# A change to a kernel

A Trainium2 kernel in raw Bass. Each change is traced through the code before it is run; then its result is given, and at the end why.

## The inputs

From the reference program:

~~~python
kernel_name = 'mk_gnn_ffn_d2_gnn_r16_1f9b7b'
~~~

The reference program's inputs, by name, type and shape:

~~~text
x: float32 [625, 768]
src: int32 [10000]
dst: int32 [10000]
edge_type_34: int32 [10000]
L0_gnn_W1: float32 [768, 768]
L0_gnn_a_src1: float32 [8, 96]
L0_gnn_a_dst1: float32 [8, 96]
L0_gnn_b1: float32 [768]
L0_gnn_W2: float32 [768, 768]
L0_gnn_a_src2: float32 [1, 768]
L0_gnn_a_dst2: float32 [1, 768]
L0_gnn_b2: float32 [768]
L0_ffn_router_w: float32 [8, 768]
L0_ffn_w1: float32 [8, 768, 192]
L0_ffn_b1: float32 [8, 192]
L0_ffn_w2: float32 [8, 192, 768]
L0_ffn_b2: float32 [8, 768]
L1_gnn_W_rel: float32 [34, 768, 768]
L1_gnn_W_root: float32 [768, 768]
L1_gnn_b_rgcn: float32 [768]
L1_gnn_W_gcn: float32 [768, 768]
L1_gnn_b_gcn: float32 [768]
L1_ffn_router_w: float32 [8, 768]
L1_ffn_probe_w: float32 [24, 768]
L1_ffn_router_emb: float32 [8, 24]
L1_ffn_fatigue: float32 [8]
L1_ffn_energy: float32 [8]
L1_ffn_w_fast1: float32 [8, 768, 192]
L1_ffn_w_slow1: float32 [8, 768, 192]
L1_ffn_h_fast1: float32 [8, 768, 192]
L1_ffn_m_gate1: float32 [8]
L1_ffn_b1: float32 [8, 192]
L1_ffn_w_fast2: float32 [8, 192, 768]
L1_ffn_w_slow2: float32 [8, 192, 768]
L1_ffn_h_fast2: float32 [8, 192, 768]
L1_ffn_m_gate2: float32 [8]
L1_ffn_b2: float32 [8, 768]
~~~

## The kernel

This version passes the check below. Parts that the changes do not touch are left out, as marked.

~~~python
import concourse.bass as bass
from concourse import mybir
import itertools
from contextlib import ExitStack, contextmanager
FP32, FP16, BF16, I32 = (mybir.dt.float32, mybir.dt.float16, mybir.dt.bfloat16, mybir.dt.int32)
ALU = mybir.AluOpType
ACT = mybir.ActivationFunctionType
AX = mybir.AxisListType
N, C = 625, 768
E_EDGES = 10000
P, NT = 125, 5
PP = P + 1
KC = C // 128
HC = C // 2
EP, EJ = 125, 80
REL = 34
W_SCALE = 64.0
T1 = REL + E_EDGES // 128
T1 += T1 % 2
UN = 4
TURNS = T1 // UN
GROUP = 3
assert (TURNS - 1) % GROUP == 0
HOTS = 8
PREFIX_AT = 24
NEG = -1.0e30
HALF = 313
# ... lines 28 to 34 stand in the diff
EARLY_CUTS = 4
FTILES = (2 * N + EXP * 127) // 128
class Tally:
    def __init__(self, sem):
        self.sem, self.base, self.n = sem, 0, 0
    def value(self):
        return self.base + self.n
    def up(self, ins, k=1):
        ins.then_inc(self.sem, k)
        self.n += k
        return ins
    @contextmanager
    def loop(self, i, per, times, first=0):
        start = self.n - first * per
        self.base, self.n = i * per + start, 0
        yield
        assert self.n == per, (self.n, per)
        self.base, self.n = 0, start + per * times
def chain(eng, tally):
    def link(ins):
        tally.up(ins)
        eng.wait_ge(tally.sem, tally.value())
    return link
def bc(ap, shape):
    return ap.to_broadcast(shape)
class Core:
    def __init__(self, nc, ctx, ins, out):
        self.nc, self.ctx, self.ins, self.out = nc, ctx, ins, out
        self.sems = []
        self.dve_chain = Tally(self.sem("dve_chain"))
        self.act_chain = Tally(self.sem("act_chain"))
        self.pool_chain = Tally(self.sem("pool_chain"))
        self.sems = []
    def sem(self, name):
        handle = self.nc.alloc_semaphore(name)
        self.sems.append(handle)
        return handle
# ... lines 72 to 75 left out
    def sb(self, name, shape, dt, ctx=None):
        return (ctx or self.ctx).enter_context(self.nc.sbuf_tensor(name, shape, dt))
    def pb(self, name, shape, dt=FP32, ctx=None):
        return (ctx or self.ctx).enter_context(self.nc.psum_tensor(name, shape, dt))
def edge_phase(K):
    nc, ins = K.nc, K.ins
    with ExitStack() as ctx:
        sb = lambda n, s, d: K.sb(n, s, d, ctx)
# ... lines 84 to 100 left out
        S = sb("S", [EP, 2, GJ], FP32)
# ... lines 102 to 104 left out
        before = sb("before", [EP, 2, REL], FP32)
# ... lines 106 to 119 left out
        s = {n: K.sem("e_" + n) for n in (
# ... lines 121 to 123 left out
        with ExitStack() as pctx:
            acc = K.pb("acc", [128, 8, 512], FP32, pctx)
            REST = N - 512
# ... lines 127 to 133 left out
            def _(eng):
# ... lines 135 to 140 left out
                eng.dma_start(K.acc_dram[0][N:N + 128, :].rearrange("p (h c) -> p h c", h=2), bc(nothing, [128, 2, HC])).then_inc(s["sums_zeroed"], 16)
                eng.dma_start(K.acc_dram[1].rearrange("(p a) (h c) -> p (a h) c", p=128, h=2), bc(nothing, [128, 12, HC])).then_inc(s["sums_zeroed"], 16)
# ... lines 143 to 148 left out
            def _(eng):
                ready = s["consts_ready"]
                eng.sem_inc(s["hots_free"], HOTS)
                eng.iota(iota_n[:, :], pattern=[[1, N]], base=0, channel_multiplier=0, allow_small_or_imprecise_dtypes=True).then_inc(ready, 1)
                eng.memset(zero16[:, :], 0.0).then_inc(ready, 1)
                eng.memset(zero[:, :], 0.0).then_inc(ready, 1)
                eng.iota(iota_g[:, :], pattern=[[1, REL]], base=0, channel_multiplier=0, allow_small_or_imprecise_dtypes=True).then_inc(ready, 1)
                eng.iota(iota_t[:, :], pattern=[[1, T1]], base=0, channel_multiplier=0, allow_small_or_imprecise_dtypes=True).then_inc(ready, 1)
                eng.iota(lane[:, :], pattern=[[0, 1]], base=N, channel_multiplier=1, allow_small_or_imprecise_dtypes=True).then_inc(ready, 1)
# ... lines 158 to 163 left out
                eng.affine_select(out=tri[:, :], in_=tri[:, :], compare_op=ALU.is_gt, fill=0.0, base=0,
                                  pattern=[[1, EP]], channel_multiplier=-1).then_inc(ready, 1)
                eng.affine_select(out=K.ident[:, :], in_=K.ident[:, :], compare_op=ALU.not_equal, fill=1.0, base=0,
                                  pattern=[[1, 128]], channel_multiplier=-1).then_inc(ready, 1)
                eng.affine_select(out=K.below[:, :], in_=K.below[:, :], compare_op=ALU.is_gt, fill=0.0, base=0,
                                  pattern=[[-1, 128]], channel_multiplier=1).then_inc(ready, 1)
# ... lines 170 to 174 left out
            def _(eng):
# ... lines 176 to 211 left out
                eng.tensor_tensor(rowcnt[:, :, 1:REL], last[:, :, 1:REL], last[:, :, 0:REL - 1], ALU.subtract).then_inc(s["rowcnt_ready"], 1)
# ... lines 213 to 291 left out
                a, cols = count_piece(NT - 1, 1)
# ... lines 293 to 301 left out
            def _(eng):
# ... lines 303 to 316 left out
                for i in range(NT):
                    for piece in range(2 if i < NT - 1 else 1):
                        a, cols = count_piece(i, piece)
# ... lines 320 to 324 left out
            def _(eng):
# ... lines 326 to 331 left out
                def column(j, u):
                    eng.wait_ge(s["hots_s_ready"], j + 1)
                    eng.wait_ge(s["hots_d_ready"], j + 1)
                    if isinstance(j, int):
                        onehot = R[:, :].rearrange("p (g j) -> p g j", j=EJ)[:, :, j]
                    else:
                        onehot = R[:, :].rearrange("p (g j) -> p g j", j=EJ)[:, :, bass.ds(j, 1)].rearrange("p g a -> p (g a)")
                    for t in range(NT):
                        tile = slice(t * P, (t + 1) * P)
                        at = REST + t * REL
                        eng.matmul(acc[0:P, 6, at:at + REL], oh_d[:, u, tile], onehot, start=False, stop=False, **kw)
                        for piece in range(2):
                            a, cols = count_piece(t, piece)
                            last = eng.matmul(a, oh_s[:, u, tile], oh_d[:, u, cols], start=False, stop=False, **kw)
                    last.then_inc(s["hots_free"], 1)
# ... lines 347 to 360 left out
                for i in range(NT):
                    if i >= 2:
                        eng.wait_ge(s["ct_stored"], i - 1)
                    for k in range(NT):
                        flat = acc[0:P, 2 * (i % 2):2 + 2 * (i % 2), :].rearrange("p b n -> p (b n)")
                        lo, hi = k * P, (k + 1) * P
# ... lines 367 to 376 left out
        eng.indirect_dma_start(out=K.slot_dram, out_offset=bass.IndirectOffsetOnAxis(ap=K.table["rowi"][:, j:j + 1], axis=0),
                               in_=K.table["record"][:, j, :], in_offset=None).then_inc(done, 16)
def turn_tables(K, eng, loaded, turned_ps):
    eng.wait_ge(loaded, 16)
    for a in range(2):
        for b in range(2):
            at = (a * 2 + b) * T1
            last = eng.transpose(turned_ps[:, at:at + T1], K.table["tables"][:, a, :, b], K.ident[0:T1, 0:T1])
    return last
def slot_columns(K, eng, link, turned, turned_ps, ready):
    slots, none, tmp, relf, lane = (K.table[n] for n in ("slots", "none", "tmp", "relf", "lane"))
    link(eng.memset(K.slot_idx[:, T1:T1 + AHEAD, 0], 0))
    link(eng.memset(K.slot_idx[:, T1:T1 + AHEAD, 1], 2 * N))
    link(eng.memset(K.dst_col[:, T1:T1 + AHEAD, :], -1.0))
    link(eng.memset(K.dst16[:, T1:T1 + AHEAD], -1.0))
    link(eng.memset(K.row_base[:, T1:T1 + AHEAD], 0.0))
    link(eng.memset(K.row_move[:, T1:T1 + AHEAD], 0.0))
    eng.wait_ge(turned, 1)
    link(eng.tensor_copy(slots[:, :, :, :].rearrange("p a b t -> p (a b t)"), turned_ps))
    link(eng.tensor_scalar(none[:, :, :], slots[:, :, 0, :], 0.0, None, ALU.is_equal))
    link(eng.tensor_scalar(K.slot_idx[:, 0:T1, 0], slots[:, 0, 0, :], 1.0, 0.0, ALU.subtract, ALU.max))
    link(eng.scalar_tensor_tensor(tmp[:, :], none[:, 1, :], 2.0 * N, slots[:, 1, 0, :], ALU.mult, ALU.add))
    link(eng.tensor_scalar(K.slot_idx[:, 0:T1, 1], tmp[:, :], 1.0, None, ALU.subtract))
    link(eng.tensor_scalar(K.dst_col[:, 0:T1, 0], slots[:, 0, 1, :], 1.0, None, ALU.subtract))
    link(eng.scalar_tensor_tensor(tmp[:, :], none[:, 1, :], -1.0, slots[:, 1, 1, :], ALU.mult, ALU.add))
    link(eng.tensor_scalar(K.dst_col[:, 0:T1, 1], tmp[:, :], 1.0, None, ALU.subtract))
    link(eng.tensor_copy(K.dst16[:, 0:T1], K.dst_col[:, 0:T1, 0]))
    link(eng.tensor_scalar(tmp[:, :], none[:, 0, :], lane[:, :], None, ALU.mult))
    link(eng.tensor_tensor(tmp[:, :], tmp[:, :], none[:, 0, :], ALU.add))
    link(eng.tensor_tensor(K.row_base[:, 0:T1], K.dst_col[:, 0:T1, 0], tmp[:, :], ALU.add))
    link(eng.tensor_scalar(K.row_move[:, 0:T1], K.row_base[:, 0:T1], -1.0, lane[:, :], ALU.mult, ALU.add))
    link(eng.tensor_scalar(tmp[:, :], K.dst_col[:, 0:T1, 0], 0.0, float(REL), ALU.max, ALU.mult))
    link(eng.tensor_tensor(tmp[:, :], tmp[:, :], relf[:, :], ALU.add))
    eng.tensor_copy(K.slot_pair[:, :], tmp[:, :]).then_inc(ready, 1)
def gather_inverse_counts(K, eng, done, start, end):
    for t in range(start, end):
        eng.indirect_dma_start(out=K.slot_inv[:, t:t + 1], out_offset=None, in_=K.qinv_dram,
                               in_offset=bass.IndirectOffsetOnAxis(ap=K.slot_pair[:, t:t + 1], axis=0)).then_inc(done, 16)
    eng.wait_ge(done, 16 * (end - start))
def measure(K, eng, i):
    for h in range(2):
        last = eng.bn_stats(K.stats[:, i, h, :], K.x[:, i, h * HC:(h + 1) * HC])
    return last
class Transposed:
    def __init__(self, K, name, src, xT, parts, psum, norm=None, halves=None):
        self.K, self.src, self.xT, self.parts, self.psum, self.norm, self.halves = K, src, xT, parts, psum, norm, halves
        self.s = {n: K.sem(name + "_" + n) for n in ("var_ready", "sd_ready", "rows_ready", "hi_ready", "lo_ready", "transposed", "copied_even", "copied_odd")}
# ... lines 424 to 438 left out
    def vector(self, eng):
        K, s = self.K, self.s
        link = chain(eng, K.dve_chain)
# ... lines 442 to 458 left out
        def normalise(i):
            eng.tensor_scalar(self.src[:, i, :], K.x[:, i, :], self.mv[:, i, 0:1], self.sd[:, i:i + 1], ALU.subtract, ALU.mult
                              ).then_inc(s["rows_ready"], 1)
# ... lines 462 to 464 left out
        for i in range(NT):
# ... lines 466 to 468 left out
            eng.tensor_tensor(self.parts[:, i, 1, :], self.src[:, i, :], self.parts[:, i, 0, :], ALU.subtract).then_inc(s["lo_ready"], 1)
            if i >= 2 and i % 2 == 0:
                self._copy(eng, i - 1)
    def scalar(self, eng, beside=None):
        K, s = self.K, self.s
# ... lines 474 to 476 left out
        for i in range(NT):
# ... lines 478 to 481 left out
            eng.activation(self.parts[:, i, 0, :], self.src[:, i, :], ACT.Copy).then_inc(s["hi_ready"], 1)
# ... lines 483 to 488 left out
        K, s = self.K, self.s
# ... lines 490 to 501 left out
class Weights:
    def __init__(self, K, name, dram, stage, parts, group=2):
        self.K, self.dram, self.stage, self.parts = K, dram, stage, parts
        self.chunks, self.group = stage.shape[1], group
        self.loads = (self.chunks + group - 1) // group
        self.s_loaded = [K.sem(name + "_loaded%d" % n) for n in range(self.loads)]
        self.s_hi, self.s_lo = K.sem(name + "_hi_ready"), K.sem(name + "_lo_ready")
# ... lines 509 to 517 left out
    def scalar(self, eng, first=0, end=None):
        for k in range(first, end or self.chunks):
            self.loaded(eng, k)
            eng.activation(self.parts[:, 0, k, :], self.stage[:, k, :], ACT.Copy, scale=W_SCALE).then_inc(self.s_hi, 1)
    def vector(self, eng, first=0, end=None):
        for k in range(first, end or self.chunks):
            eng.wait_ge(self.s_hi, k + 1)
            eng.scalar_tensor_tensor(self.parts[:, 1, k, :], self.stage[:, k, :], W_SCALE, self.parts[:, 0, k, :],
                                     ALU.mult, ALU.subtract).then_inc(self.s_lo, 1)
# ... lines 527 to 529 left out
    ins = None
# ... lines 531 to 537 left out
def project_tiles(eng, psum, xT, W, waits, done, free=None, free_base=0):
# ... lines 539 to 552 left out
def gat_project(K, name, B, src, norm, w, a_src, a_dst, heads, ch, h_sb):
    nc = K.nc
    with ExitStack() as ctx:
        psum = K.pb(name + "_ps", [128, 8, 512], FP32, ctx)
# ... lines 557 to 559 left out
        W = Weights(K, name + "_w", rows_view(w), B["stage"], B["wparts"])
        s = {n: K.sem(name + "_" + n) for n in ("a_loaded", "projected", "h_ready", "ones_ready", "inverse_gathered", "tabled")}
        a_bc = B["a_bc"]
        block = ctx.enter_context(nc.Block())
        @block.sync
        def _(eng):
            W.sync(eng)
            for n, a in enumerate((a_src, a_dst)):
                eng.dma_start(a_bc[:, n, :], a.rearrange("h c -> (h c)").partition_broadcast(P)).then_inc(s["a_loaded"], 16)
            if heads > 1:
                eng.wait_ge(s["tabled"], 16 * (EJ - TABLED_FIRST))
                eng.dma_start(K.table["tables"][:, :, :, :].rearrange("t a l b -> t a (l b)"),
                              K.slot_dram.rearrange("(a t l) b -> t a (l b)", a=2, l=128)).then_inc(K.s_table_loaded, 16)
            eng.wait_ge(s["a_loaded"], 32)
        @block.gpsimd
        def _(eng):
            for i in range(NT):
                last = eng.memset(h_sb[:, i, :, ch:ch + 1], 1.0)
            last.then_inc(s["ones_ready"], 1)
            eng.wait_ge(s["ones_ready"], 1)
# ... lines 580 to 586 stand in the diff
            T.vector(eng)
            W.vector(eng)
            eng.wait_ge(s["a_loaded"], 32)
            for i in range(NT):
                eng.wait_ge(s["h_ready"], i + 1)
                for n, al in enumerate((B["al_s"], B["al_d"])):
                    prod = B["prod"][:, n, :].rearrange("p (h c) -> p h c", c=ch)
                    link(eng.tensor_tensor(prod, h_sb[:, i, :, 0:ch], a_bc[:, n, :].rearrange("p (h c) -> p h c", c=ch), ALU.mult))
                    link(eng.tensor_reduce(al[:, 0:heads, i], prod, AX.X, ALU.add))
        @block.scalar
        def _(eng):
            T.scalar(eng)
            W.scalar(eng)
            for i in range(NT):
                eng.wait_ge(s["projected"], i + 1)
                for b in range(2):
                    if heads == 1:
                        out, ps = h_sb[:, i, 0, b * HC:(b + 1) * HC], pO[i % 2][0:P, b, 0:HC]
                    else:
                        hb = heads // 2
                        out = h_sb[:, i, b * hb:(b + 1) * hb, 0:ch]
                        ps = pO[i % 2][0:P, b, 0:HC].rearrange("p (h c) -> p h c", c=ch)
                    last = eng.activation(out, ps, ACT.Copy, scale=1.0 / W_SCALE)
                last.then_inc(s["h_ready"], 1)
        @block.tensor
        def _(eng):
# ... lines 613 to 623 stand in the diff
        eng.dma_start(small["b1"][:, :, :], K.ins[L + "b1"].rearrange("e (t p) -> p e t", p=FH)).then_inc(done, 16)
        eng.dma_start(small["en"][:, 0, :], K.ins[L + "energy"].partition_broadcast(P)).then_inc(done, 16)
        eng.dma_start(small["en"][:, 1, :], K.ins[L + "fatigue"].partition_broadcast(P)).then_inc(done, 16)
# ... lines 627 to 665 stand in the diff
            eng.wait_ge(s["bias_loaded"], 16)
            if heads == 1:
                finish["sync"](eng)
# ... lines 669 to 696 stand in the diff
                    eng.scalar_tensor_tensor(prob[:, k, :], ex[:, k % 2, :], 1.0, K.counts[:, k, :], ALU.min, ALU.mult
                                             ).then_inc(s["p_ready"], 1)
                make_arg(0)
                for k in range(1, NT):
# ... lines 701 to 747 stand in the diff
                    make_ex(k - 2)
# ... lines 749 to 789 stand in the diff
                for i in range(NT):
                    if heads == 1 and i >= 2:
                        eng.wait_ge(s["out_free"], i - 1)
# ... lines 793 to 800 stand in the diff
                            ins = eng.matmul(psum[0:P, a + 1, 0:HC + 1], w, h_sb[:, k, 0, HC:C + 1], start=k == 0, stop=k == NT - 1)
                    if heads == 1:
# ... lines 803 to 820 stand in the diff
        sb = lambda n, s, d: K.sb(n, s, d, ctx)
        B = {
# ... lines 823 to 830 stand in the diff
        B["a_bc"], B["prod"] = (turns_raw[:, 2 * n * C:2 * (n + 1) * C].rearrange("p (b c) -> p b c", b=2) for n in range(2))
        norm = {"measured": True, "mv": sb("mv", [P, NT, 2], FP32), "sd": sb("sd", [P, NT], FP32)}
        h1 = sb("h1", [P, NT, HEADS, HD + 1], FP32)
        h2 = h1[:, :, :, :].rearrange("p i h c -> p i (h c)")[:, :, 0:C + 1].unsqueeze(2)
        B["prob"] = [a[:, 0:NT * N].rearrange("p (k n) -> p k n", n=N) for a in (
            B["stage"][0:P, :, :].rearrange("p k n -> p (k n)"), B["parts"][:, :, :, :].bitcast(FP32).rearrange("p i a c -> p (i a c)"))]
        K.s_table_loaded = K.sem("table_loaded")
        gat_project(K, "g1", B, B["g"], norm, ins["L0_gnn_W1"], ins["L0_gnn_a_src1"], ins["L0_gnn_a_dst1"], HEADS, HD, h1)
        grown = h1[:, :, :, :].rearrange("p i h c -> p (i h c)")[:, 0:NT * C].rearrange("p (i c) -> p i c", c=C)
        def elu_vector(eng, link, s):
            for i in range(NT):
                eng.wait_ge(s["finish_b"], i + 1)
                link(eng.tensor_scalar(grown[:, i, :], grown[:, i, :], 1.0, 1.0, ALU.min, ALU.subtract))
                eng.tensor_tensor(B["g"][:, i, :], B["g"][:, i, :], grown[:, i, :], ALU.max)
        def elu_scalar(eng, s):
            eng.wait_ge(s["out_free"], HEADS + 2)
            for i in range(NT):
                eng.activation(grown[:, i, :], B["g"][:, i, :], ACT.Exp).then_inc(s["finish_b"], 1)
        gat_attend(K, "a1", B, HEADS, HD, h1, {"bias": ins["L0_gnn_b1"], "vector": elu_vector, "scalar": elu_scalar})
# ... lines 850 to 852 left out
        up_loaded = [K.sem("up_chunk%d" % u) for u in range(UPS)]
        up_hi, up_lo = K.sem("up_hi"), K.sem("up_lo")
# ... lines 855 to 859 left out
        def cut_up_hi(eng, s):
            for e in range(EXP):
                eng.wait_ge(up_loaded[e % UPS], 16 * (e // UPS + 1))
                eng.activation(K.up[:, 0, :, e, :], up_stage[:, e % UPS, :, :], ACT.Copy, scale=W_SCALE).then_inc(up_hi, 1)
# ... lines 864 to 867 left out
        def residual(eng, link, s, psum):
            rec = B["rec"]
            eng.wait_ge(s["bias_loaded"], 16)
            link(eng.tensor_tensor(K.x[:, :, :], K.x[:, :, :], bc(B["bias"][:, :].unsqueeze(1), [P, NT, C]), ALU.add))
# ... lines 872 to 885 left out
def ffn_phase(K, layer):
    nc, ins = K.nc, K.ins
# ... lines 888 to 890 left out
    NS = 2 * NT
    DOWNS, XS, YS = 5, 4, 5
    FLAT = F * C // 128
    CW = 2 * C
    with ExitStack() as ctx:
        sb = lambda n, s, d: K.sb("f%d_%s" % (layer, n), s, d, ctx)
# ... lines 897 to 899 left out
        parts_raw = sb("parts", [128, NT * 2 * C], FP16)
        parts = parts_raw[0:P, :].rearrange("p (i a c) -> p i a c", i=NT, a=2)
# ... lines 902 to 916 left out
        turned = sb("turned", [128, 2, 2 * C], FP16)
# ... lines 918 to 934 left out
        values = sb("values", [P, NS, 3], FP16)
        chosen = sb("chosen", [P, 2, NT, EXP], FP32)
        rest = xT_raw[0:P, XS * 2 * C:].bitcast(FP32)
        past, ranks, over, before, slots, picked, reached = (
            rest[:, a:b] for a, b in itertools.pairwise(itertools.accumulate((FTILES * EXP, (NT + 1) * EXP, EXP * NT, EXP * EXP, NT * EXP, NS * EXP, NS * (FTILES + 1)), initial=0)))
        past, before, slots, ranks = (v.rearrange("p (i e) -> p i e", e=EXP) for v in (past[0:1, :], before, slots, ranks))
        over = over.rearrange("p (e i) -> p e i", i=NT)
# ... lines 942 to 945 left out
        base = sb("base", [P, EXP], FP32)
# ... lines 947 to 957 left out
        row = sb("row", [128, FTILES], I32)
# ... lines 959 to 968 left out
        psum = K.pb("f%d_ps" % layer, [128, 8, 512], FP32, ctx)
        pT = [psum[:, 4 + 2 * b:6 + 2 * b, :].bitcast(FP16) for b in range(2)]
        T = Transposed(K, "f%d_t" % layer, xn, xT, parts, pT, norm)
        s = {n: K.sem("f%d_%s" % (layer, n)) for n in (
# ... lines 973 to 976 left out
        s_down = [K.sem("f%d_down_chunk%d" % (layer, c)) for c in range(DOWNS)]
        gathered = [K.sem("f%d_gathered%d" % (layer, u)) for u in range(XS)]
        s_set = [K.sem("f%d_set%d" % (layer, u)) for u in range(2)]
        summed = [K.sem("f%d_summed%d" % (layer, i)) for i in range(NT)]
        s_wrote = [K.sem("f%d_wrote%d" % (layer, u)) for u in range(YS)]
        if layer == 0:
            sums = K.up[:, :, :, :, :].rearrange("q a k e f -> q (a k e f)")[0:P, 0:4 * NT * C].bitcast(FP32).rearrange("p (i a c) -> p i a c", i=NT, a=2)
# ... lines 984 to 986 left out
        flat = lambda a: a.rearrange("p e f -> p (e f)")
# ... lines 988 to 991 left out
        def _(eng):
# ... lines 993 to 1013 left out
            eng.dma_start(K.xn_dram.rearrange("(i p) c -> p i c", p=P), parts[:, :, :, :].rearrange("p i a c -> p i (a c)")).then_inc(s["stored"], 16)
# ... lines 1015 to 1031 left out
            if layer == 0:
# ... lines 1033 to 1036 left out
                for i in range(NT):
                    for p, q in ((0, 112), (112, P)):
                        eng.dma_start(sums[p:q, i, :, :], both[i * P + p:i * P + q, :, :]).then_inc(summed[i], 16)
# ... lines 1040 to 1042 left out
        def _(eng):
# ... lines 1044 to 1056 left out
            eng.affine_select(out=sooner[:, :], in_=sooner[:, :], compare_op=ALU.is_gt, fill=0.0, base=0,
                              pattern=[[1, P]], channel_multiplier=-1).then_inc(s["pool_ready"], 1)
            link(eng.memset(ahead[:, :, :], 1.0))
            eng.affine_select(out=ahead[:, :, :], in_=ahead[:, :, :], compare_op=ALU.is_gt, fill=0.0, base=0,
                              pattern=[[1, EXP], [-1, EXP]], channel_multiplier=0).then_inc(s["pool_ready"], 1)
# ... lines 1062 to 1101 left out
        def _(eng):
# ... lines 1103 to 1235 left out
        def _(eng):
# ... lines 1237 to 1245 left out
            def hidden(t):
# ... lines 1247 to 1250 left out
                for c in range(2):
                    act = eng.activation(h[:, t % 2, c, :], pU[t % 2][:, c, :], ACT.Gelu if layer == 0 else ACT.Relu,
                                         bias=flat(b1[:, bass.ds(e, 1), c:c + 1]), scale=1.0 / W_SCALE)
# ... lines 1254 to 1298 left out
        def _(eng):
# ... lines 1300 to 1345 left out
            def lower(t, e):
# ... lines 1347 to 1355 left out
                for c in range(2):
                    rows = slice(0, FH + c)
# ... lines 1358 to 1378 left out
def project_block(K, name, src, norm, xT, parts, W, out, sync, vector, beside, gpsimd):
    with ExitStack() as ctx:
        psum = K.pb(name + "_ps", [128, 8, 512], FP32, ctx)
# ... lines 1382 to 1384 left out
        s = {n: K.sem(name + "_" + n) for n in ("projected", "out_ready", "extra", "biases_loaded", "zeroed")}
        block = ctx.enter_context(K.nc.Block())
        @block.sync
        def _(eng):
# ... lines 1389 to 1392 left out
        def _(eng):
            gpsimd(eng, T, s)
        @block.vector
        def _(eng):
# ... lines 1397 to 1402 left out
        def _(eng):
# ... lines 1404 to 1412 left out
        def _(eng):
# ... lines 1414 to 1420 left out
        self.K, self.stage = K, stage
        self.parts = K.ring[:, :].rearrange("p (a k n) -> p a k n", a=2, k=MERGE_CHUNKS)
# ... lines 1423 to 1455 left out
        self.K, self.wstage, self.rows, self.gcol = K, wstage, (rows_a, rows_b), gcol
# ... lines 1457 to 1468 left out
        eng.nop(nofuse=True)
        eng.indirect_dma_start(out=self.rows[0][:, b, :], out_offset=None, in_=self.K.xn_dram,
                               in_offset=bass.IndirectOffsetOnAxis(ap=self.gcol[:, b, 0:1], axis=0)).then_inc(self.s_gathered[b], 16)
        eng.indirect_dma_start(out=self.rows[1][:, b, :], out_offset=None, in_=self.K.xn_dram,
                               in_offset=bass.IndirectOffsetOnAxis(ap=self.gcol[:, b, 1:2], axis=0),
                               bounds_check=N - 1, oob_is_err=False).then_inc(self.s_gathered[b], 16)
def relation_phase(K, wstage, wring, relation, h1, w_gcn, merged, load_sums, add_gcn_bias, small_loaded):
    nc, ins = K.nc, K.ins
    rows, gathered = relation.rows, relation.s_gathered
    with ExitStack() as ctx:
        sb = lambda n, s, d: K.sb(n, s, d, ctx)
        rowsT = sb("r_rowsT", [128, 2, 2, KC, 128], FP16)
        S = sb("r_S", [128, 2, 2, 128], FP16)
        earlier = sb("r_earlier", [128, 128], FP16)
# ... lines 1483 to 1505 left out
        def col(a, t):
# ... lines 1507 to 1512 left out
        def _(eng):
# ... lines 1514 to 1531 left out
        def _(eng):
            def step(t, u, first):
                b = (u + AHEAD) % UN
                eng.wait_ge(s["meaned"], t + (AHEAD - UN + 1))
                eng.nop(nofuse=True)
                relation.gather(eng, t + AHEAD, b)
                if first and u == 0:
                    eng.wait_ge(s["seeded"], 16)
                if not (first and u < 2):
                    eng.wait_ge(scattered[u % 2], (t - u % 2) * 8)
                eng.nop(nofuse=True)
                eng.wait_ge(s["scol_ready"], t + 1)
                eng.nop(nofuse=True)
                eng.wait_ge(s["msg_ready"], t + 1)
                eng.nop(nofuse=True)
                eng.indirect_dma_start(out=K.acc_dram[u % 2], out_offset=bass.IndirectOffsetOnAxis(ap=scol[:, u:u + 1], axis=0),
                                       in_=msg[:, u, :], in_offset=None, compute_op=ALU.add).then_inc(scattered[u % 2], 16)
# ... lines 1549 to 1561 left out
        def _(eng):
# ... lines 1563 to 1565 left out
            def hi(t, b, free):
# ... lines 1567 to 1573 left out
            def step(t, u, first):
                hi(t + 1, (u + 1) % 2, not (first and u == 0))
                flag = number(eng, K.first_row, t, 2)
                for slot in range(2):
                    with eng.If(flag == slot + 1):
                        rel = number(eng, K.rel_row, t, REL - 1)
                        eng.wait_ge(relation.s_staged[slot], (rel + (1 + slot)) * 8)
                        eng.nop(nofuse=True)
                        if not (first and u == 0):
                            eng.wait_ge(s["multiplied"], t)
                            eng.nop(nofuse=True)
                        cut(slot)
                eng.wait_ge(s["multiplied"], t + 1)
                if not first:
                    eng.wait_ge(scattered[u % 2], (t - u % 2) * 8 - 16)
                    eng.nop(nofuse=True)
                eng.activation(msg[:, u, :].rearrange("p (h n) -> p h n", h=2), pO[u % 2][:, :, 0:HC], ACT.Copy, scale=col(K.slot_inv, t)
                               ).then_inc(s["msg_ready"], 1)
# ... lines 1592 to 1596 left out
        def _(eng):
# ... lines 1598 to 1603 left out
            def lo(t, b):
# ... lines 1605 to 1608 left out
            def select(t, u, free):
# ... lines 1610 to 1612 left out
                row = pT[b][:, 1, 256:384]
# ... lines 1614 to 1626 left out
            def step(t, u, first):
                lo(t + 1, (u + 1) % 2)
                select(t + 2, (u + 2) % UN, not (first and u < 2))
                flag = number(eng, K.first_row, t, 2)
                for slot in range(2):
                    with eng.If(flag == slot + 1):
                        rel = number(eng, K.rel_row, t, REL - 1)
                        cut(slot, rel * KC + KC)
# ... lines 1635 to 1642 left out
        def _(eng):
            def spread(t, b):
                eng.matmul(pT[b][:, 1, 256:384], bc(col(K.dst16, t), [128, 128]), K.ident16[:, :], start=True, stop=True).then_inc(s["spread"], 1)
# ... lines 1646 to 1661 left out
            def step(t, u, first):
                b = (u + 1) % UN
                turn = 32 * (1 + (u + 1) // UN) if first else (t - u) * (32 // UN) + 32 * (1 + (u + 1) // UN)
                rel = number(eng, K.rel_row, t, REL - 1)
                slot = rel % 2
                eng.wait_ge(s["w_lo"], rel + 1)
                eng.nop(nofuse=True)
                if not (first and u < 2):
                    eng.wait_ge(s["msg_ready"], t - 1)
                    eng.nop(nofuse=True)
                mean(t + 1, b, turn)
                eng.wait_ge(s["copied"], t + 1)
                eng.nop(nofuse=True)
                spread(t + 2, u % 2)
                for k in range(KC):
                    w = [wring[:, bass.ds(slot, 1), a, k, :].rearrange("p s n -> p (s n)") for a in range(2)]
                    last = three_products(eng, [pO[u % 2][:, h, 0:HC] for h in range(2)], rowsT[:, u % 2, 0, k, :], rowsT[:, u % 2, 1, k, :],
                                          w[0], w[1], k == 0, k == KC - 1)
                last.then_inc(s["multiplied"], 1)
# ... lines 1681 to 1683 left out
def gcn_phase(K, h1, halves, load_sums, xT, parts, W, z, dinv, merged):
    with ExitStack() as ctx:
        psum = K.pb("n_ps", [128, 8, 512], FP32, ctx)
# ... lines 1687 to 1693 left out
        def _(eng):
# ... lines 1695 to 1699 left out
        def _(eng):
# ... lines 1701 to 1715 left out
        def _(eng):
# ... lines 1717 to 1740 left out
        def _(eng):
# ... lines 1742 to 1753 left out
def rgcn_phase(K):
    nc, ins = K.nc, K.ins
    with ExitStack() as ctx:
        sb = lambda n, s, d: K.sb("q_" + n, s, d, ctx)
        rows = sb("parts", [128, 2 * KC * XW + NT * 2 * C], FP16)
        xT = rows[:, 0:2 * KC * XW].rearrange("p (a k n) -> p a k n", a=2, k=KC)
        parts = rows[0:P, 2 * KC * XW:].rearrange("p (i a c) -> p i a c", i=NT, a=2)
# ... lines 1761 to 1764 left out
        bias = sb("bias", [P, C], FP32)
# ... lines 1766 to 1811 left out
        w_gcn.parts = sb("gcn_parts", [128, 2, KC, C], FP16)
# ... lines 1813 to 1823 left out
        K = Core(nc, ctx, ins, out)
        K.x = K.sb("x", [P, NT, C], FP32)
        K.stats = K.sb("stats", [P, NT, 2, 6], FP32)
        K.ident = K.sb("ident", [128, 128], FP32)
        K.ident16 = K.sb("ident16", [128, 128], FP16)
        K.below = K.sb("below", [128, 128], FP16)
        K.graph = K.sb("graph", [128, 3 * NT * N + 1], BF16)
        K.counts = K.graph[0:P, 0:2 * NT * N].bitcast(FP32).rearrange("p (i n) -> p i n", n=N)
        K.maskT = K.graph[0:P, 2 * NT * N:3 * NT * N].rearrange("p (i n) -> p i n", n=N)
        K.deg = K.sb("deg", [P, NT], FP32)
        K.slot_idx = K.sb("slot_idx", [128, T1 + AHEAD, 2], I32)
        K.dst_col = K.sb("dst_col", [128, T1 + AHEAD, 2], FP32)
        K.dst16 = K.sb("dst16", [128, T1 + AHEAD], FP16)
        K.row_base = K.sb("row_base", [128, T1 + AHEAD], FP32)
        K.row_move = K.sb("row_move", [128, T1 + AHEAD], FP32)
        K.slot_inv = K.sb("slot_inv", [128, T1], FP32)
        K.slot_pair = K.sb("slot_pair", [128, T1], I32)
        K.rel_row = K.sb("rel_row", [1, T1], I32)
        K.live_row = K.sb("live_row", [1, 3], I32)
        K.first_row = K.sb("first_row", [1, T1], I32)
        K.slot_dram = nc.dram_tensor("slot_dram", (2 * T1 * 128, 2), FP32).ap()
        K.qinv_dram = nc.dram_tensor("qinv_dram", (REL * N, 1), FP32).ap()
        K.acc_dram = [nc.dram_tensor("acc_dram%d" % a, (6 * 128, C), FP32).ap() for a in range(2)]
        K.xn_dram = nc.dram_tensor("xn_dram", (N, 2 * C), FP16).ap()
        K.y_dram = nc.dram_tensor("y_dram", (2 * N, C), FP32).ap()
        K.down_dram = nc.dram_tensor("down_dram", (EXP, 2, F * C), FP16).ap()
# ... lines 1850 to 1876 left out
    arrays, ins = {}, {}
# ... lines 1878 to 1880 left out
        ins[name] = nc.dram_tensor(f"in_{name}_dram", a.shape, _mybir.dt.from_np(a.dtype), kind="ExternalInput").ap()
# ... lines 1882 to 1888 left out
~~~

## The check

Each version is built for the chip and then run in the instruction-level simulator with its race detector on. The run must end, and the outputs must be finite and agree with the reference within bounds. A version can fail by a data race, a semaphore race, a deadlock, NaN or inf, wrong values, a read of memory that it has not written, or a refusal by the build. The simulator fills memory that was never written with NaN and refuses most reads of bytes that still belong to an earlier tile.

## Change 1, to the kernel above

~~~diff
--- before.py
+++ after.py
@@ -28,7 +28,7 @@
 XW = 2 * HALF
 HEADS, HD = 8, 96
 TABLED_FIRST = 49
-INV_A1 = 80
+INV_A1, INV_G2 = 64, 92
 AHEAD = 4
 EXP, F, FT = 8, 192, 12
 FH = F // 2
@@ -580,7 +580,7 @@
             if heads > 1:
                 scatter_records(K, eng, s["tabled"], TABLED_FIRST, EJ)
             else:
-                gather_inverse_counts(K, eng, s["inverse_gathered"], INV_A1, T1)
+                gather_inverse_counts(K, eng, s["inverse_gathered"], INV_A1, INV_G2)
         @block.vector
         def _(eng):
             link = chain(eng, K.dve_chain)
@@ -613,11 +613,6 @@
             T.tensor(eng)
             T.wait_done(eng)
             project_tiles(eng, pO, B["xT"], W, lambda i: None, s["projected"], s["h_ready"])
-def column_pieces(k):
-    lo, hi = k * P, (k + 1) * P
-    if hi <= 512:
-        return [(lo, hi, 0)]
-    return [(lo, 512, 0), (512, hi, 512 - lo)]
 def load_small(K, eng, done):
     L, small = "L1_ffn_", K.small
     with K.nc.allow_non_contiguous_dma("a bias to a column per hidden tile"):
@@ -627,39 +622,24 @@
     eng.dma_start(small["emb"][:, :, :], K.ins[L + "router_emb"].partition_broadcast(P)).then_inc(done, 16)
 def gat_attend(K, name, B, heads, ch, h_sb, finish):
     nc = K.nc
-    pair = min(heads, 2)
+    J = heads * NT
     with ExitStack() as ctx:
         psum = K.pb(name + "_ps", [128, 8, 512], FP32, ctx)
-        flat = lambda b: psum[:, b:b + 2, :].rearrange("p b n -> p (b n)")
-        row = lambda b: flat(b)[0:P, 0:N]
-        s = {n: K.sem(name + "_" + n) for n in ("cs_ready", "als_ready", "max_done", "uv_made", "uv_ready", "bc_ready", "rows_copied", "t1_ready", "arg_ready",
+        flat = psum[:, :, :].rearrange("p b n -> p (b n)")
+        u_at, v_at = (0, 2 * N), (N, 3 * N)
+        row = lambda at: flat[0:P, at:at + N]
+        turned_ps = psum[0:3 * J, 7, 0:3 * P].rearrange("j (q n) -> j q n", q=3)
+        as_parts = B["as_parts"][:, 0:3 * J].rearrange("p (a j) -> p a j", a=3)
+        uv_parts = B["uv_parts"][:, 0:6 * J].rearrange("p (q a j) -> p q a j", q=2, a=3)
+        left = B["left"][:, 0:2 * J].rearrange("p (q j) -> p q j", q=2)
+        pick, turned = B["pick"][0:3 * J, 0:J], B["turned"][0:3 * J, :, :]
+        s = {n: K.sem(name + "_" + n) for n in ("pick_ready", "as_split", "as_turned", "as_rows", "uv_turned", "uv_rows", "als_ready", "max_done", "uv_made", "bc_ready", "t1_ready", "arg_ready",
                                                 "e_ready", "p_ready", "pv_done", "out_free", "finish_a", "finish_b", "bias_loaded", "inverse_gathered", "table_turned", "columns_ready")}
         mx, mm, u_all, v_all, s2_all = (B["small"][:, n, 0:heads, :] for n in range(5))
-        junk = B["parts"][:, :, :, :].bitcast(BF16).rearrange("p i a c -> p (i a c)")[:, 0:NT * N].rearrange("p (i n) -> p i n", n=N)
+        junk = B["parts"][:, :, :, :].bitcast(BF16).rearrange("p i a c -> p (i a c)")[:, 0:2 * NT * N].rearrange("p (u i n) -> p u i n", u=2, n=N)
         t1, arg, ex, rec = B["t1"], B["arg"], B["ex"], B["rec"]
         block = ctx.enter_context(nc.Block())
-        rows = B["rows"]
-        sums = [psum[0:P, 4 + b, 0:NT * (ch + 1)].rearrange("p (i c) -> p i c", c=ch + 1) for b in range(2)] if heads > 1 else None
-        def of(a, h):
-            return a[:, h, :] if isinstance(h, int) else a[:, bass.ds(h, 1), :].rearrange("p a i -> p (a i)")
-        def column(a, h, k):
-            return a[:, h, k:k + 1] if isinstance(h, int) else a[:, bass.ds(h, 1), k:k + 1].rearrange("p a i -> p (a i)")
-        def turns(eng, step, tally=None, per=0, between=None):
-            for b in range(pair):
-                step(b, b)
-            if heads > 2:
-                if between:
-                    between()
-                with eng.Fori(1, heads // 2) as i:
-                    if tally:
-                        with tally.loop(i, per, heads // 2, 1):
-                            for b in range(2):
-                                step(i * 2 + b, b)
-                    else:
-                        for b in range(2):
-                            step(i * 2 + b, b)
-        def over(h, least):
-            return not isinstance(h, int) or h >= least
+        sums = [psum[0:P, 5 + b, 0:NT * (ch + 1)].rearrange("p (i c) -> p i c", c=ch + 1) for b in range(2)] if heads > 1 else None
         @block.sync
         def _(eng):
             eng.dma_start(B["bias"][:, :], finish["bias"].partition_broadcast(P)).then_inc(s["bias_loaded"], 16)
@@ -669,28 +649,37 @@
         @block.vector
         def _(eng):
             link = chain(eng, K.dve_chain)
-            def maximum(h, b):
+            def split(parts, values, rest):
+                link(eng.tensor_copy(parts[0], values))
+                link(eng.tensor_tensor(rest, values, parts[0], ALU.subtract))
+                link(eng.tensor_copy(parts[1], rest))
+                return eng.tensor_tensor(parts[2], rest, parts[1], ALU.subtract)
+            eng.tensor_copy(B["identb"][:, :], K.ident16[:, :])
+            split([as_parts[:, a, :] for a in range(3)], B["al_s"][:, 0:heads, :].rearrange("p h i -> p (h i)"), left[:, 0, :]).then_inc(s["as_split"], 1)
+            def maximum(h):
                 eng.wait_ge(s["als_ready"], h + 1)
                 eng.nop(nofuse=True)
                 for i in range(NT):
-                    last = eng.tensor_tensor_reduce(out=junk[:, i, :], in0=row(2 * b), in1=K.maskT[:, i, :], scale=1.0, scalar=-3.0e38,
-                                                    op0=ALU.add, op1=ALU.max, accum_out=B["max_cur"][:, b, i:i + 1])
-                link(last)
-                eng.tensor_copy(of(mx, h), B["max_cur"][:, b, :]).then_inc(s["max_done"], 1)
-            turns(eng, maximum, K.dve_chain, 2, lambda: slot_columns(K, eng, link, s["table_turned"], psum[:, 6, 0:4 * T1], s["columns_ready"]))
+                    last = eng.tensor_tensor_reduce(out=junk[:, h % 2, i, :], in0=row(u_at[h % 2]), in1=K.maskT[:, i, :], scale=1.0, scalar=-3.0e38,
+                                                    op0=ALU.add, op1=ALU.max, accum_out=mx[:, h, i:i + 1])
+                last.then_inc(s["max_done"], 1)
+            for h in range(heads):
+                maximum(h)
+                if heads > 1 and h == 1:
+                    slot_columns(K, eng, link, s["table_turned"], psum[:, 6, 0:4 * T1], s["columns_ready"])
             eng.wait_ge(s["max_done"], heads)
             a_s, a_d = B["al_s"][:, 0:heads, :], B["al_d"][:, 0:heads, :]
             link(eng.tensor_scalar(s2_all, a_s, 0.2, None, ALU.mult))
             link(eng.tensor_tensor(mm, a_d, mx, ALU.add))
             link(eng.scalar_tensor_tensor(mm, mm, 0.2, mm, ALU.mult, ALU.max))
             link(eng.tensor_tensor(u_all, a_d, mm, ALU.subtract))
-            eng.scalar_tensor_tensor(v_all, a_d, 0.2, mm, ALU.mult, ALU.subtract).then_inc(s["uv_made"], 1)
-            def weights(h, b):
-                prob = B["prob"][b]
-                eng.wait_ge(s["rows_copied"], h + 1)
+            link(eng.scalar_tensor_tensor(v_all, a_d, 0.2, mm, ALU.mult, ALU.subtract))
+            split([uv_parts[:, :, a, :] for a in range(3)], B["small"][:, 2:4, 0:heads, :].rearrange("p q h i -> p q (h i)"), left).then_inc(s["uv_made"], 1)
+            def weights(h):
+                prob = B["prob"][h % 2]
                 def make_arg(k):
                     eng.wait_ge(s["t1_ready"], h * NT + (k + 1))
-                    eng.scalar_tensor_tensor(arg[:, k % 2, :], rows[:, b, 1, :], column(s2_all, h, k), t1[:, k % 2, :], ALU.add, ALU.max
+                    eng.scalar_tensor_tensor(arg[:, k % 2, :], row(v_at[h % 2]), s2_all[:, h, k:k + 1], t1[:, k % 2, :], ALU.add, ALU.max
                                              ).then_inc(s["arg_ready"], 1)
                 def make_prob(k):
                     eng.wait_ge(s["e_ready"], h * NT + (k + 1))
@@ -701,47 +690,43 @@
                     make_arg(k)
                     make_prob(k - 1)
                 make_prob(NT - 1)
-            def normalise(h, b):
+            def normalise(h):
+                b = h % 2
                 eng.wait_ge(s["out_free"], h + 2)
                 eng.wait_ge(s["pv_done"], h + 1)
                 link(eng.tensor_scalar(rec[:, :], sums[b][:, :, ch], 1e-16, None, ALU.add))
                 link(eng.reciprocal(rec[:, :], rec[:, :]))
-                cols = slice(h * ch, (h + 1) * ch) if isinstance(h, int) else bass.ds(h * ch, ch)
+                cols = slice(h * ch, (h + 1) * ch)
                 for i in range(NT):
                     last = eng.scalar_tensor_tensor(B["g"][:, i, cols], sums[b][:, i, 0:ch], rec[:, i:i + 1], B["bias"][:, cols], ALU.mult, ALU.add)
                 last.then_inc(s["out_free"], 1)
-            def step(h, b):
-                if over(h, 1):
-                    weights(h - 1, 1 - b)
-                if over(h, 2):
-                    normalise(h - 2, b)
             if heads > 1:
                 eng.wait_ge(s["bias_loaded"], 16)
-            turns(eng, step, K.dve_chain, 4)
-            weights(heads - 1, pair - 1)
+            for h in range(heads):
+                weights(h)
+                if h >= 1:
+                    normalise(h - 1)
             if heads > 1:
-                normalise(heads - 2, 0)
-                normalise(heads - 1, 1)
+                normalise(heads - 1)
                 eng.wait_ge(s["out_free"], heads + 2)
                 finish["vector"](eng, link, s)
             else:
                 finish["vector"](eng, link, s, psum)
         @block.scalar
         def _(eng):
-            def current(h, b):
-                if over(h, 2):
-                    eng.wait_ge(s["als_ready"], h - 1)
-                eng.copy(B["cur"][:, b, 0, :], of(B["al_s"], h)).then_inc(s["cs_ready"], 1)
-            turns(eng, current)
-            def weights(h, b):
+            eng.wait_ge(s["as_turned"], 1)
+            eng.copy(turned[:, 0, :], turned_ps[:, 0, :]).then_inc(s["as_rows"], 1)
+            eng.wait_ge(s["uv_turned"], 1)
+            eng.copy(turned[:, 1:3, :], turned_ps[:, 1:3, :]).then_inc(s["uv_rows"], 1)
+            def weights(h):
                 def make_t1(k):
-                    eng.activation(t1[:, k % 2, :], rows[:, b, 0, :], ACT.Identity, bias=column(B["al_s"], h, k)).then_inc(s["t1_ready"], 1)
+                    eng.activation(t1[:, k % 2, :], row(u_at[h % 2]), ACT.Identity, bias=B["al_s"][:, h, k:k + 1]).then_inc(s["t1_ready"], 1)
                 def make_ex(k):
                     eng.wait_ge(s["arg_ready"], h * NT + (k + 1))
                     if k >= 2:
                         eng.wait_ge(s["p_ready"], h * NT + (k - 1))
                     eng.activation(ex[:, k % 2, :], arg[:, k % 2, :], ACT.Exp).then_inc(s["e_ready"], 1)
-                eng.wait_ge(s["rows_copied"], h + 1)
+                eng.wait_ge(s["bc_ready"], h + 1)
                 make_t1(0)
                 make_t1(1)
                 for k in range(2, NT):
@@ -749,41 +734,52 @@
                     make_t1(k)
                 make_ex(NT - 2)
                 make_ex(NT - 1)
-            def step(h, b):
-                if over(h, 2):
-                    eng.wait_ge(s["bc_ready"], h - 1)
-                eng.copy(B["cur"][:, b, 1, :], of(u_all, h))
-                eng.copy(B["cur"][:, b, 2, :], of(v_all, h)).then_inc(s["uv_ready"], 1)
-                if over(h, 1):
-                    weights(h - 1, 1 - b)
-                eng.wait_ge(s["bc_ready"], h + 1)
-                eng.copy(rows[:, b, 0, :], row(0))
-                eng.copy(rows[:, b, 1, :], row(2)).then_inc(s["rows_copied"], 1)
-            eng.wait_ge(s["uv_made"], 1)
-            turns(eng, step)
-            weights(heads - 1, pair - 1)
+            for h in range(heads):
+                weights(h)
             finish["scalar"](eng, s)
         @block.gpsimd
         def _(eng):
+            link = chain(eng, K.pool_chain)
+            link(eng.memset(pick, 0.0))
+            for a in range(3):
+                last = eng.affine_select(out=pick, in_=pick, compare_op=ALU.not_equal, fill=1.0, base=-a * J, pattern=[[-1, J]], channel_multiplier=1)
+                if a < 2:
+                    link(last)
+            last.then_inc(s["pick_ready"], 1)
             if heads > 1:
                 eng.sem_inc(s["out_free"], 2)
                 eng.wait_ge(s["columns_ready"], 1)
                 gather_inverse_counts(K, eng, s["inverse_gathered"], 0, INV_A1)
+            else:
+                gather_inverse_counts(K, eng, s["inverse_gathered"], INV_G2, T1)
         @block.tensor
         def _(eng):
-            def spread(bank, col):
+            def spread(at, q, h):
                 for i in range(NT):
-                    for lo, hi, off in column_pieces(i):
-                        ins = eng.matmul(flat(bank)[:, lo:hi], bc(col[:, i:i + 1], [P, 128]), K.ident[0:P, off:off + hi - lo],
-                                         start=True, stop=True)
+                    lo, hi = at + i * P, at + (i + 1) * P
+                    edge = min(hi, (lo // 512 + 1) * 512)
+                    for a, b in ((lo, edge), (edge, hi)):
+                        if a < b:
+                            ins = eng.matmul(flat[:, a:b], bc(pick[:, h * NT + i:h * NT + i + 1], [3 * J, 128]), turned[:, q, a - lo:b - lo],
+                                             start=True, stop=True)
                 return ins
-            def spread_sources(h, b):
-                if over(h, 2):
+            eng.wait_ge(s["as_split"], 1)
+            eng.matmul(turned_ps[:, 0, :], B["as_parts"][:, 0:3 * J], B["identb"][0:P, 0:P], start=True, stop=True).then_inc(s["as_turned"], 1)
+            eng.wait_ge(s["pick_ready"], 1)
+            eng.wait_ge(s["as_rows"], 1)
+            for h in range(heads):
+                if h >= 2:
                     eng.wait_ge(s["max_done"], h - 1)
-                eng.wait_ge(s["cs_ready"], h + 1)
-                spread(2 * b, B["cur"][:, b, 0, :]).then_inc(s["als_ready"], 1)
-            turns(eng, spread_sources, between=lambda: turn_tables(K, eng, K.s_table_loaded, psum[:, 6, 0:4 * T1]).then_inc(s["table_turned"], 1))
-            def multiply(h, b):
+                spread(u_at[h % 2], 0, h).then_inc(s["als_ready"], 1)
+                if heads > 1 and h == 1:
+                    turn_tables(K, eng, K.s_table_loaded, psum[:, 6, 0:4 * T1]).then_inc(s["table_turned"], 1)
+            eng.wait_ge(s["uv_made"], 1)
+            for q in range(2):
+                last = eng.matmul(turned_ps[:, 1 + q, :], B["uv_parts"][:, q * 3 * J:(q + 1) * 3 * J], B["identb"][0:P, 0:P], start=True, stop=True)
+            last.then_inc(s["uv_turned"], 1)
+            eng.wait_ge(s["uv_rows"], 1)
+            def multiply(h):
+                b = h % 2
                 eng.wait_ge(s["p_ready"], h * NT + NT)
                 if heads > 1:
                     eng.wait_ge(s["out_free"], h + 1)
@@ -793,8 +789,7 @@
                     for k in range(NT):
                         w = B["prob"][b][:, k, i * P:(i + 1) * P]
                         if heads > 1:
-                            v = h_sb[:, k, h, :] if isinstance(h, int) else h_sb[:, k, bass.ds(h, 1), :].rearrange("p a c -> p (a c)")
-                            ins = eng.matmul(sums[b][:, i, :], w, v, start=k == 0, stop=k == NT - 1)
+                            ins = eng.matmul(sums[b][:, i, :], w, h_sb[:, k, h, :], start=k == 0, stop=k == NT - 1)
                         else:
                             a = (6, 4)[i % 2]
                             eng.matmul(psum[0:P, a, 0:HC], w, h_sb[:, k, 0, 0:HC], start=k == 0, stop=k == NT - 1)
@@ -803,18 +798,14 @@
                         ins.then_inc(s["pv_done"], 1)
                 if heads > 1:
                     ins.then_inc(s["pv_done"], 1)
-            def step(h, b):
-                if over(h, 1):
-                    eng.wait_ge(s["rows_copied"], h)
-                eng.wait_ge(s["uv_ready"], h + 1)
-                spread(0, B["cur"][:, b, 1, :])
-                spread(2, B["cur"][:, b, 2, :]).then_inc(s["bc_ready"], 1)
-                if over(h, 2):
-                    multiply(h - 2, b)
-            turns(eng, step)
-            if heads > 1:
-                multiply(heads - 2, 0)
-            multiply(heads - 1, pair - 1)
+            for h in range(heads):
+                if h >= 2:
+                    eng.wait_ge(s["arg_ready"], (h - 1) * NT)
+                spread(u_at[h % 2], 1, h)
+                spread(v_at[h % 2], 2, h).then_inc(s["bc_ready"], 1)
+                if h >= 1:
+                    multiply(h - 1)
+            multiply(heads - 1)
 def gat_phase(K):
     nc, ins = K.nc, K.ins
     with ExitStack() as ctx:
@@ -823,8 +814,9 @@
             "xT": sb("xT", [128, 2, KC, XW], FP16), "parts": sb("parts", [P, NT, 2, C], FP16),
             "stage": sb("stage", [128, KC, C], FP32), "wparts": sb("wparts", [128, 2, KC, C], FP16),
             "al_s": sb("al_s", [P, HEADS, NT], FP32), "al_d": sb("al_d", [P, HEADS, NT], FP32),
-            "small": sb("small", [P, 5, HEADS, NT], FP32), "cur": sb("cur", [P, 2, 3, NT], FP32),
-            "max_cur": sb("max_cur", [P, 2, NT], FP32), "rec": sb("rec", [P, NT], FP32), "rows": sb("spread", [P, 2, 2, N], FP32), "bias": sb("bias", [P, C], FP32), "g": sb("g", [P, NT, C], FP32),
+            "small": sb("small", [P, 5, HEADS, NT], FP32), "rec": sb("rec", [P, NT], FP32),
+            "identb": sb("identb", [128, 128], BF16), "pick": sb("pick", [3 * HEADS * NT, HEADS * NT], BF16), "turned": sb("turned_rows", [3 * HEADS * NT, 3, P], BF16),
+            "as_parts": sb("as_parts", [P, 3 * HEADS * NT], BF16), "uv_parts": sb("uv_parts", [P, 6 * HEADS * NT], BF16), "left": sb("left", [P, 2 * HEADS * NT], FP32), "bias": sb("bias", [P, C], FP32), "g": sb("g", [P, NT, C], FP32),
         }
         turns_raw = sb("turns", [P, 6 * N], FP32)
         B["t1"], B["arg"], B["ex"] = (turns_raw[:, 2 * n * N:2 * (n + 1) * N].rearrange("p (b n) -> p b n", b=2) for n in range(3))
~~~

### Trace

1. The diff, hunk by hunk.
 - `INV_G2` is added and `INV_A1` becomes 64. The inverse-count gathers split as 0..64, 64..92 and 92..112.
 - `column_pieces` is removed.
 - In `gat_attend`, `rows`, `cur` and `max_cur` go. Rows now lie packed in PSUM at `u_at = (0, 2 * N), (N, 3 * N)`, the transposes go to bank 7, and `sums` moves to banks 5 and 6.
 - Vector: three-way BF16 split, unrolled heads, `make_arg` reading PSUM.
 - Scalar: copies of `turned_ps`, and `make_t1` reading PSUM.
 - GpSimd: `pick`, plus the late gathers.
 - Tensor: `spread` from `pick` and `turned`, with new waits.
 - `gat_phase`: new small buffers.

2. Gather ranges. T1 = 34 + 78 = 112. The three ranges cover 0..111 once each. Each call uses its own block's `inverse_gathered` semaphore and waits for 16 times its own count: 1024, 448 and 320. `columns_ready` precedes the first, and the others lie in later blocks. No column is missed.

3. New SBUF names. `rows` alone frees 10,000 bytes per partition. The new tiles add about 2.1 KiB, so space does not grow. `junk` takes 2*5*625*2 = 12,500 bytes out of `parts`' 15,360.
 Is the reuse of `junk[:, h % 2]` at head 2 ordered after head 0? Tensor waits `max_done` for h - 1 = 1 before raising `als_ready` to 3, and `maximum(2)` waits for 3. The doubled buffer therefore closes it.

4. Values of the spread. J = 40 for eight heads, 3J = 120 partitions. `split` stores bf16(x), bf16(rest) and the remaining part, which carries an fp32 value in three 8-bit pieces. The transpose puts part a of column j on partition a*40 + j. The three `affine_select` calls with `base=-a * J` set `pick[p, j]` to 1 where p - j = 0, 40 or 80. A broadcast column of `pick` times `turned[:, q, :]` sums the three parts onto all 128 output partitions. For heads = 1, J = 5 and 3J = 15, which also fits. The uv view takes `small` rows 2 and 3, namely u and v. Values come out right.

5. First writers of the new buffers.
 - `identb` is copied ahead of the linked split operations, and `as_split` gates Tensor.
 - `pick` is gated by `pick_ready`, raised after the last select; the two earlier ones are linked.
 - `turned[:, 0]` is gated by `as_rows` and `turned[:, 1:3]` by `uv_rows`.
 - `uv_made` follows all of `uv_parts`.
 Nothing is read unwritten.

6. Progress and double buffers.
 - `spread` for h = 2 waits `arg_ready` ≥ 5, which is all of head 0; for h = 7 it waits ≥ 30, which is heads 0 to 5. An argument implies its `t1`, so both reads of the old u and v bytes are finished.
 - `multiply(0)` waits `p_ready` 5 and `out_free` 1; GpSimd supplies 2. `multiply(2)` waits 3, raised by `normalise(0)`.
 - Vector runs weights 0, weights 1, normalise 0, weights 2, so `prob[0]` is not rewritten before `pv_done` 1.
 - Last trip: `multiply(7)` waits `p_ready` 40 and `out_free` 8, which is 2 plus six normalised heads; `normalise(6)` needs only `pv_done` 7.
 No cycle appears.

7. PSUM banks in the maximum phase. A bank has 512 fp32 columns. u0 occupies 0..624, banks 0 and 1. u1 occupies 1250..1874, banks 2 and 3. `maximum(0)` reads banks 0 and 1 while Tensor writes u1 in banks 2 and 3. Head 2 returns to banks 0 and 1 after `max_done` 1. `turn_tables` uses 448 columns of bank 6. The transposes use bank 7. This phase keeps engines apart.

8. PSUM banks in the weights phase. v0 is 625..1249, banks 1 and 2. v1 is 1875..2499, banks 3 and 4. Hence bank 1 holds the end of u0 and the start of v0; bank 2 holds v0's 1024..1249 and u1's 1250..1535; bank 3 holds the end of u1 and the start of v1. Does any wait keep two engines out of one bank?
 Head 0: after `bc_ready` 1, Scalar issues `make_t1(0)` then `make_t1(1)`, each reading 0..624. Vector needs only `t1_ready` 1 for `make_arg(0)`, which reads 625..1249. `make_t1(1)` and `make_arg(0)` both touch bank 1 on partitions 0 to 124, and nothing orders them. The old code read both operands from SBUF `rows`, so this overlap is new. It also happens for the single head of the second layer.

9. Tensor against the readers. After raising `bc_ready` to 1, Tensor goes to h = 1. The only wait there is under `if h >= 2:`, so `spread(u_at[1], 1, 1)` starts at once. Its piece for i = 0 writes 1250..1374, in bank 2, all 128 partitions. Meanwhile `make_arg(0..4)` of head 0 reads 1024..1249 of bank 2. No semaphore orders that write against those reads.
 At h = 2 the wait for `arg_ready` 5 clears head 0, but head 1 may then be reading u1 through Scalar in bank 2 while Tensor writes v0 into 1024..1249.
 The removed block is what kept this apart: Tensor waited for `rows_copied` of the previous head before respreading banks 0 to 3.

10. Weight of that overlap. The Trainium skill's PSUM page says two engines touching one bank and quadrant at once collide even at disjoint columns, reads against reads included, that the hardware does not arbitrate, and that guarding must go by bank and not by address. The byte ranges are properly ordered here; the bank ranges are not.

11. Other operands. `make_arg` has one PSUM tensor input, with `s2_all` and `t1` in SBUF, so it is legal. Each matmul piece is cut at a multiple of 512 by `edge`. `sums` needs 5*97 = 485 columns, within one bank. The second layer's `multiply` banks 4 to 7 are free of u0 and v0, and bank 7's transposes are finished by then.

12. Forecast. Values, progress, space and first writes hold. What remains is unordered access by different engines to shared banks: Tensor writing u1 in bank 2 while Vector reads v0 there, and Scalar with Vector in bank 1. It arises in the first head and recurs at every head change. A check that looked only at bytes would let it by, so some chance of passing remains; a PSUM bank conflict is expected first.

Verdict before the run: it fails with a data race (chance of passing: 36 in 100).

### Result

The version failed with a data race.

~~~text
PsumBankConflict: PSUM bank conflict (core 0): DVE READ(a1_ps) and the earlier Activation READ(a1_ps) both use PSUM bank 1, partitions 0-31, and nothing orders them: the earlier instruction is Activation instruction #206 and engine DVE is only synchronized with Activation instructions through #205.
Prior Instruction I-2558 : ACT Activation out=[dt.float32@turns_set+625:[[3750, 125], [1, 625]]] in=[dt.float32@a1_ps_set:[[4096, 125], [1, 625]], dt.float32@al_s_set+1:[[40, 125], [1, 1]], 1, 0] func=ActivationFunctionType.Identity  update:S[a1_t1_ready]++1
Current Instruction I-2282 : DVE TensorScalarPtr wait:S[a1_t1_ready]>=1 out=[dt.float32@turns_set+1250:[[3750, 125], [1, 625]]] in=[dt.float32@a1_ps_set+625:[[4096, 125], [1, 625]], dt.float32@small_set+160:[[200, 125], [1, 1]], dt.float32@turns_set:[[3750, 125], [1, 625]]] op0=AluOpType.add reverse0=False op1=AluOpType.max reverse1=False apply_transpose=False is_tensor_scalar_addr=False is_scalar_tensor_tensor=True is_tensor_tensor_scan=False negate_second_output=False  update:S[a1_arg_ready]++1
~~~

## Trying a fix

Step 8 found this: Activation I-2558 is `make_t1(1)` reading u0 at 0..624, DVE I-2282 is `make_arg(0)` reading v0 at 625..1249, and its `a1_t1_ready` wait of 1 leaves bank 1 unordered. Step 9's Tensor overlap needs mending too: bank-aligned rows plus a wait before each v.

~~~diff
--- before.py
+++ after.py
@@ -627,5 +627,5 @@
         psum = K.pb(name + "_ps", [128, 8, 512], FP32, ctx)
         flat = psum[:, :, :].rearrange("p b n -> p (b n)")
-        u_at, v_at = (0, 2 * N), (N, 3 * N)
+        u_at, v_at = (0, 1024), 2048
         row = lambda at: flat[0:P, at:at + N]
         turned_ps = psum[0:3 * J, 7, 0:3 * P].rearrange("j (q n) -> j q n", q=3)
@@ -640,5 +640,5 @@
         t1, arg, ex, rec = B["t1"], B["arg"], B["ex"], B["rec"]
         block = ctx.enter_context(nc.Block())
-        sums = [psum[0:P, 5 + b, 0:NT * (ch + 1)].rearrange("p (i c) -> p i c", c=ch + 1) for b in range(2)] if heads > 1 else None
+        sums = [psum[0:P, 6 + b, 0:NT * (ch + 1)].rearrange("p (i c) -> p i c", c=ch + 1) for b in range(2)] if heads > 1 else None
         @block.sync
         def _(eng):
@@ -680,5 +680,5 @@
                 def make_arg(k):
                     eng.wait_ge(s["t1_ready"], h * NT + (k + 1))
-                    eng.scalar_tensor_tensor(arg[:, k % 2, :], row(v_at[h % 2]), s2_all[:, h, k:k + 1], t1[:, k % 2, :], ALU.add, ALU.max
+                    eng.scalar_tensor_tensor(arg[:, k % 2, :], row(v_at), s2_all[:, h, k:k + 1], t1[:, k % 2, :], ALU.add, ALU.max
                                              ).then_inc(s["arg_ready"], 1)
                 def make_prob(k):
@@ -800,8 +800,8 @@
                     ins.then_inc(s["pv_done"], 1)
             for h in range(heads):
-                if h >= 2:
-                    eng.wait_ge(s["arg_ready"], (h - 1) * NT)
                 spread(u_at[h % 2], 1, h)
-                spread(v_at[h % 2], 2, h).then_inc(s["bc_ready"], 1)
+                if h >= 1:
+                    eng.wait_ge(s["arg_ready"], h * NT)
+                spread(v_at, 2, h).then_inc(s["bc_ready"], 1)
                 if h >= 1:
                     multiply(h - 1)
~~~

The two u rows take banks 0-1 and 2-3, the single v row 4-5, the sums 6 and 7. The wait for `h * NT` frees v before it is rewritten, and also the u pair used one head later. Tables and transposes leave banks 6 and 7 before the sums arrive; the single head's products reach bank 4 after `p_ready` 5. No wait cycle appears. A fault in left-out lines of the second layer remains the main risk. Chance of passing: 86 in 100.

The patched version passed the check.

In this run the detector found no two engines using one bank and quadrant unordered; the patched version was not run on a chip. The patch cures the fault: u keeps its pair and v has banks 4 and 5. It gives up v's double buffer, so Tensor rewrites v only after all arguments of the previous head; the first v has no such wait and needs none. Moving the rows and putting that wait in place of the one for `(h - 1) * NT` were tested only together, so neither is proven alone.

## Why change 1 failed

The rule that decides it is on the Trainium skill's PSUM page: two engines must not use one bank and quadrant together, reads against reads included, even at disjoint columns. Before the change both rows were read from SBUF `rows`, once `rows_copied` had been raised. On a chip the page reports colliding reads returning wrong data with error 1004; here the two reads likely overlap in time (not run).

The trace in hindsight. Step 8 decided it, and holds. Step 6 is false in "`normalise(6)` needs only `pv_done` 7": it also waits for `out_free` ≥ 8, which 2 plus heads 0 to 5 supply, so its finding of no cycle stands. Step 9's second fault, Tensor writing bank 2 beside the readers of head 0 or 1, follows from the printed code but is not named by the message. The patched version does not have it: in this phase the two u rows and the v row share no bank, and Tensor waits for `arg_ready` at `h * NT` before rewriting v. The deciding steps rested on no left-out line, but the second layer's calls, which steps 2, 8 and 11 assume, are not printed.

To carry over. When an edit makes engines use PSUM directly instead of SBUF copies, work out which 512-column fp32 banks each operand covers, and check that accesses by different engines to one bank and 32-partition quadrant are ordered, reads against reads included.
